# A change to a kernel

A Trainium2 kernel in raw Bass. Each change is traced through the code before it is run; then its result is given, and at the end why.

## The inputs

From the reference program:

~~~python
kernel_name = 'mk_gnn_resnorm_d4_gnn_r16_723f54'
~~~

The reference program's inputs, by name, type and shape:

~~~text
x: float32 [6250, 128]
src: int32 [100000]
dst: int32 [100000]
edge_attr_4: float32 [100000, 4]
edge_attr_8: float32 [100000, 8]
edge_weight: float32 [100000]
L0_gnn_l1_Wl: float32 [128, 128]
L0_gnn_l1_bl: float32 [128]
L0_gnn_l1_Wr: float32 [128, 128]
L0_gnn_l1_br: float32 [128]
L0_gnn_l1_att: float32 [128]
L0_gnn_l1_Wres: float32 [128, 128]
L0_gnn_l1_bias: float32 [128]
L0_gnn_l2_Wl: float32 [128, 128]
L0_gnn_l2_bl: float32 [128]
L0_gnn_l2_Wr: float32 [128, 128]
L0_gnn_l2_br: float32 [128]
L0_gnn_l2_att: float32 [128]
L0_gnn_l2_Wres: float32 [128, 128]
L0_gnn_l2_bias: float32 [128]
L1_gnn_W1: float32 [257, 128]
L1_gnn_b1: float32 [128]
L1_gnn_W2: float32 [128, 128]
L1_gnn_b2: float32 [128]
L1_gnn_U1: float32 [256, 128]
L1_gnn_c1: float32 [128]
L1_gnn_U2: float32 [128, 128]
L1_gnn_c2: float32 [128]
L2_gnn_W1_s: float32 [32, 32]
L2_gnn_W1_v: float32 [32, 32]
L2_gnn_mW0: float32 [8, 64]
L2_gnn_mb0: float32 [64]
L2_gnn_mW1: float32 [64, 64]
L2_gnn_mb1: float32 [64]
L2_gnn_mW2: float32 [64, 128]
L2_gnn_mb2: float32 [128]
L2_gnn_W2_s: float32 [64, 64]
L2_gnn_W2_v: float32 [64, 32]
L2_gnn_Ws_s: float32 [32, 32]
L2_gnn_Ws_v: float32 [32, 32]
L3_gnn_W1_w: float32 [128, 128]
L3_gnn_W1_b: float32 [128]
~~~

## The kernel

This version passes the check below. Parts that the changes do not touch are left out, as marked.

~~~python
from contextlib import ExitStack
import concourse.bass as bass
from concourse import mybir
P = 128
NODES = 6250
EDGES = 100000
D = 128
WINDOWS = -(-NODES // P)
NPAD = WINDOWS * P
GROUP = 4
UNROLL = 8
STEP = GROUP * UNROLL
BLOCKS = 7
TABLE = BLOCKS * P
TILES_B = -(-(EDGES // P + WINDOWS + 1) // STEP) * STEP
TILES_A = -(-(EDGES // P + 2 * WINDOWS + 1) // STEP) * STEP
# ... lines 17 to 28 left out
AX = mybir.AxisListType
assert TILES_A <= TABLE and NBATCH * BATCH == WINDOWS and COUNT_P * 800 == EDGES
def wait(eng, sem, value):
    if isinstance(value, int) and value <= 0:
        return
    eng.wait_ge(sem, value)
def uses(q, r, ring):
    return r * (UNROLL // ring) + q // ring
def run_groups(eng, groups, stages):
    last = max(lag for lag, _ in stages)
    def peeled(g):
        for lag, f in stages:
            if 0 <= g - lag < groups:
                f(g - lag, (g - lag) % UNROLL, (g - lag) // UNROLL)
    head = 2 * UNROLL
    for g in range(head):
        peeled(g)
    with eng.Fori(head // UNROLL, groups // UNROLL) as r:
        for q in range(UNROLL):
            for lag, f in stages:
                back = (lag - q + UNROLL - 1) // UNROLL if lag > q else 0
                f(r * UNROLL + (q - lag), (q - lag) % UNROLL, r - back)
    for g in range(groups, groups + last):
        peeled(g)
# ... lines 53 to 65 left out
def allocate(nc, ctx, t):
    def sb(name, shape, dt=F32):
        return ctx.enter_context(nc.sbuf_tensor(name, shape, dt))
    def dram(name, shape, dt=F32):
        return nc.dram_tensor(name, shape, dt, kind="Internal").ap()
# ... lines 71 to 76 left out
    t.offsets = {n: sb(f"offsets_{n}", [P, BLOCKS], I32) for n in ("A", "B", "Bprev", "ew", "ea4", "ea8")}
# ... lines 78 to 80 left out
    t.same = {x: sb(f"same_{x}", [P, TABLE]) for x in "AB"}
# ... lines 82 to 114 left out
def prepare_schedule(nc, t, x, src, dst, edge_weight, edge_attr_4, edge_attr_8):
    with nc.cleanup_on_exit(), ExitStack() as ctx:
        def sem(name):
            return nc.alloc_semaphore("ps" + "_" + name)
        def sb(name, shape, dt=F32):
            return ctx.enter_context(nc.sbuf_tensor("ps_" + name, shape, dt))
# ... lines 121 to 157 left out
        with nc.Block() as block:
# ... lines 159 to 203 left out
            def _(dve):
# ... lines 205 to 210 left out
                step(dve.tensor_scalar(t.ident[:, :], t.iota_f[:, :], t.iota_p[:, :], None, ALU.is_equal))
# ... lines 212 to 227 left out
                step(dve.memset(tile0["B"][:, 0:1], 0.0))
                step(dve.tensor_tensor_scan(tile0["B"][:, 1:], t.ones[:, 0:WINDOWS], tiles[:, :], 0.0, ALU.mult, ALU.add))
                step(dve.tensor_tensor(tile0["A"][:, :], tile0["B"][:, :], t.iota_f[:, 0:WINDOWS + 1], ALU.add))
                step(dve.scalar_tensor_tensor(out=shift["B"][:, :], in0=tiles[:, :], scalar=-float(P), in1=count[:, :],
                                              op0=ALU.mult, op1=ALU.add))
                step(dve.tensor_scalar(shift["A"][:, :], shift["B"][:, :], -float(P), None, ALU.add))
                step(dve.tensor_scalar(shift["A"][:, WINDOWS - 1:], shift["A"][:, WINDOWS - 1:], float(P), None, ALU.add))
                for k in "AB":
                    step(dve.tensor_scalar(last_f[k][:, :], tile0[k][:, 1:], -1.0, 0.0, ALU.add, ALU.max))
                    step(dve.tensor_copy(t.last_tile[k][:, :], last_f[k][:, :]))
                    for b in range(BLOCKS):
# ... lines 239 to 243 left out
                        if k == "A":
                            step(dve.tensor_scalar(junk[:, 0:WINDOWS], tile0["A"][:, 0:WINDOWS], tile, 0.0, ALU.is_equal, ALU.add,
# ... lines 246 to 249 left out
                    if k == "B":
                        step(dve.tensor_scalar(t.start["B"][:, :], pos[:, :], float(EDGE0), None, ALU.add))
# ... lines 252 to 259 left out
                step(dve.tensor_scalar(edge_f[:, :], t.start["B"][:, :], -1.0, None, ALU.add))
                step(dve.tensor_copy(t.offsets["Bprev"][:, :], edge_f[:, :]))
                for name, k in (("ew", 1), ("ea4", 4), ("ea8", 8)):
                    step(dve.tensor_scalar(edge_f[:, :], t.start["B"][:, :], -float(EDGE0), float(k), ALU.add, ALU.mult))
                    step(dve.tensor_copy(t.offsets[name][:, :], edge_f[:, :]))
def prepare_tables(nc, t):
    with nc.cleanup_on_exit(), ExitStack() as ctx:
        def sem(name):
            return nc.alloc_semaphore("pt" + "_" + name)
        def sb(name, shape, dt=F32):
            return ctx.enter_context(nc.sbuf_tensor("pt_" + name, shape, dt))
        src_i = {k: sb(f"src_i_{k}", [P, BLOCKS, P], I32) for k in "AB"}
        src_f = {k: sb(f"src_f_{k}", [P, BLOCKS, P]) for k in "AB"}
        width = {"A": P, "B": P + 2}
# ... lines 274 to 306 left out
        def gather(pool, out, source, name, b):
            return pool.indirect_dma_start(
                out=out, out_offset=None, in_=source.rearrange("(n o) -> n o", o=1),
                in_offset=bass.IndirectOffsetOnAxis(ap=t.offsets[name][:, b:b + 1], axis=0))
        with nc.Block() as block:
# ... lines 312 to 336 left out
            def _(dve):
# ... lines 338 to 346 left out
                f = dst_f["B"]
                step(dve.tensor_tensor(seg[:, :, :], f[:, :, 1:P + 1], f[:, :, 0:P], ALU.not_equal))
                step(dve.tensor_scalar(seg[:, :, :], seg[:, :, :], -BIG, None, ALU.mult))
                step(dve.tensor_tensor(last[:, :, :], f[:, :, 1:P + 1], f[:, :, 2:P + 2], ALU.is_equal))
                step(dve.scalar_tensor_tensor(out=last[:, :, :].rearrange("p b e -> p (b e)"), in0=last[:, :, :].rearrange("p b e -> p (b e)"),
                                              scalar=float(FAR), in1=rel["B"][:, :, :].rearrange("p b e -> p (b e)"), op0=ALU.mult, op1=ALU.add))
                dve.engine_nop().then_inc(s_ready, 1)
                dve.wait_ge(s_wrow, 64)
                for k in "AB":
                    step(dve.memset(t.same[k][:, 0:1], 0.0))
                    step(dve.tensor_tensor(t.same[k][:, 1:], wrow[k][:, 1:], wrow[k][:, 0:TABLE - 1], ALU.is_equal))
                step(dve.tensor_scalar(t.newwin[:, :], t.same["A"][:, :], -1.0, BIG, ALU.add, ALU.mult))
# ... lines 359 to 370 left out
def gather_rows(pool, t, sched, groups, table, width, slots, rows, s_rows_used, used_per_group, s_index, s_gathered, s_tick):
    def stage(g, q, r):
        wait(pool, s_gathered[q], 16 * GROUP * r)
        wait(pool, s_rows_used, (g - UNROLL + 1) * used_per_group)
        pool.sem_inc(s_tick, 1)
        pool.tensor_copy(slots[:, q, :], t.src[sched][:, bass.ds(g * GROUP, GROUP)]).then_inc(s_index, 1)
        wait(pool, s_index, g + 1)
        pool.sem_inc(s_tick, 1)
        for j in range(GROUP):
            pool.indirect_dma_start(out=rows[:, q, j, 0:width], out_offset=None, in_=table,
                                    in_offset=bass.IndirectOffsetOnAxis(ap=slots[:, q, j:j + 1], axis=0)).then_inc(s_gathered[q], 16)
    run_groups(pool, groups, [(0, stage)])
def load_windows(nc, sp, t, sched, g, table, out, sem):
    _, windows = nc.values_load_multi_w_load_instructions(
        t.window_row[sched][0:1, bass.ds(g * GROUP, GROUP)], engines=[mybir.EngineType.SP], min_val=0, max_val=WINDOWS - 1)
    for j in range(GROUP):
        sp.dma_start(out[:, j, :], table.rearrange("(w p) d -> w p d", p=P)[bass.ds(windows[j], 1)]
# ... lines 388 to 390 left out
def load_last(nc, sp, t, sched, b, slab, out, sem):
# ... lines 392 to 394 left out
    for w in range(BATCH):
        sp.dma_start(out[:, w, :], slab[bass.ds(tiles[w], 1)].rearrange("w p d -> p (w d)")).then_inc(sem, 16)
# ... lines 397 to 402 left out
        def sb(name, shape, dt=F32):
            return ctx.enter_context(nc.sbuf_tensor(f"an{layer}_" + name, shape, dt))
# ... lines 405 to 409 left out
        acc = sb("acc", [P, 2, BATCH, D + 1])
# ... lines 411 to 498 left out
                last.then_inc(s_wturn, 1)
                pe.wait_ge(s_wt, 1)
                for b in range(NBATCH):
                    p = b % 2
                    if layer == 0:
                        pe.wait_ge(s_in[p], 16 * (b // 2 + 1))
                    else:
                        pe.wait_ge(s_h, b + 1)
                    wait(pe, s_ht, b)
                    for w in range(BATCH):
                        last = pe.transpose(turned[:, w // 4, (w % 4) * P:(w % 4 + 1) * P], H[:, p, w, :], t.ident[:, :])
                    last.then_inc(s_turn, 1)
                    pe.wait_ge(s_ht, b + 1)
                    for w in range(BATCH):
                        n = b * BATCH + w
                        wait(pe, s_o, n - 3)
                        pe.matmul(prod[:, n % 4, 0:3 * P], HT[:, w, :], WT[:, :, :].rearrange("k m n -> k (m n)"),
                                  start=True, stop=True).then_inc(s_prod, 1)
def attention_sweep(nc, t, layer, att):
    groups = TILES_A // GROUP
    C = D + 1
    with nc.cleanup_on_exit(), ExitStack() as ctx:
        def sem(name):
            return nc.alloc_semaphore(f"as{layer}" + "_" + name)
        def sb(name, shape, dt=F32):
            return ctx.enter_context(nc.sbuf_tensor(f"as{layer}_" + name, shape, dt))
        def ps(name, shape):
            return ctx.enter_context(nc.psum_tensor(f"as{layer}_" + name, shape, F32))
        slots = sb("slots", [P, UNROLL, GROUP], I32)
        rows = sb("rows", [P, UNROLL, GROUP, C + 1])
        xr = sb("xr", [P, 4, GROUP, C])
        dst_row = sb("dst_row", [P, 4, GROUP * P])
        hot_t = sb("hot_t", [P, 4, GROUP, P])
        outside = sb("outside", [P, 2, GROUP, P])
        relu = sb("relu", [P, 2, GROUP, P])
        att_row = sb("att_row", [P, P])
        part = sb("part", [P, 2, GROUP])
        score = sb("score", [P, 4, GROUP])
# ... lines 537 to 543 stand in the diff
        score_row = ps("score_row", [P, GROUP, P])
        edge_max = ps("edge_max", [P, 512])
        total = ps("total", [P, 2, 512])
        s_att = sem("s_att")
        s_init = sem("s_init")
        s_tick = sem("s_tick")
        s_index = sem("s_index")
        s_pace = sem("s_pace")
        s_gathered = [sem(f"s_gathered{q}") for q in range(UNROLL)]
        s_window = [sem(f"s_window{q}") for q in range(4)]
        s_hot = sem("s_hot")
        s_z = sem("s_z")
        s_relu = sem("s_relu")
        s_outside = sem("s_outside")
        s_part = sem("s_part")
        s_score = sem("s_score")
        s_row = sem("s_row")
        s_tmax = sem("s_tmax")
        s_max = sem("s_max")
        s_emax = sem("s_emax")
        s_sub = sem("s_sub")
        s_args = sem("s_args")
        s_exps = sem("s_exps")
        s_weight = sem("s_weight")
        s_total = sem("s_total")
        s_acc = sem("s_acc")
        s_stored = [sem(f"s_stored{q}") for q in range(4)]
        def pair(ap, h):
            return ap[:, h, 0:2 * C]
        with nc.Block() as block:
            @block.gpsimd
            def _(pool):
                gather_rows(pool, t, "A", groups, t.xl[layer], C, slots, rows, s_total, 1, s_index, s_gathered, s_tick)
            @block.sync
            def _(sp):
                sp.dma_start(att_row[:, :], row(att)).then_inc(s_att, 16)
                def stage(g, q, r):
                    wait(sp, s_z, g - 3)
                    wait(sp, s_hot, g - 3)
                    load_windows(nc, sp, t, "A", g, t.xr[layer], xr[:, q % 4], s_window[q % 4])
                    sp.dma_start(dst_row[:, q % 4, :], t.dst_rows["A"].rearrange("(g j) e -> g (j e)", j=GROUP)[bass.ds(g, 1)]
                                 .to_broadcast([P, GROUP * P])).then_inc(s_window[q % 4], 16)
                run_groups(sp, groups, [(0, stage)])
                for q in range(4):
                    sp.wait_ge(s_stored[q], 16 * groups // 4)
            @block.scalar
            def _(act):
                def store(g, q, r):
                    wait(act, s_acc, GROUP * (g + 1))
                    act.dma_start(t.slab_att[layer][bass.ds(g * GROUP, GROUP)].rearrange("j p c -> p j c"), acc[:, q % 4]).then_inc(s_stored[q % 4], 16)
                def relu_z(g, q, r):
                    wait(act, s_z, g + 1)
                    wait(act, s_score, g - 1)
                    act.activation(relu[:, q % 2].rearrange("p (h j) d -> p h j d", h=2),
                                   z[:, q % 2, :, 0:2 * C].rearrange("p h (j c) -> p h j c", c=C)[:, :, :, 1:], ACT.Relu).then_inc(s_relu, 1)
                def outside_t(g, q, r):
                    wait(act, s_hot, g + 1)
                    wait(act, s_max, g - 1)
# ... lines 602 to 616 stand in the diff
                                         start=True, stop=True)
                    last.then_inc(s_emax, 1)
                def z_g(g, q, r):
                    wait(pe, s_gathered[q], 16 * GROUP * (r + 1))
                    wait(pe, s_window[q % 4], 16 * (GROUP + 1) * (uses(q, r, 4) + 1))
                    wait(pe, s_hot, g + 1)
                    wait(pe, s_relu, g - 1)
                    wait(pe, s_score, g - 1)
                    for h in range(2):
                        pe.matmul(pair(z[:, q % 2], h), t.ident[:, :], rows[:, q, 2 * h:2 * h + 2, 0:C], start=True, stop=False,
                                  skip_group_check=True)
                        for j in (2 * h, 2 * h + 1):
                            c = (j % 2) * C
                            last = pe.matmul(z[:, q % 2, h, c:c + C], hot_t[:, q % 4, j, :], xr[:, q % 4, j, :], start=False, stop=True,
                                             skip_group_check=True)
                    last.then_inc(s_z, 1)
                def total_g(g, q, r):
                    wait(pe, s_weight, g + 1)
                    wait(pe, s_acc, GROUP * g)
                    for j in range(GROUP):
                        last = pe.matmul(total[:, j // 2, (j % 2) * C:(j % 2 + 1) * C], weight[:, q % 2, j, :], rows[:, q, j, 1:C + 1],
                                         start=True, stop=True)
                    last.then_inc(s_total, 1)
                def score_row_g(g, q, r):
                    wait(pe, s_score, g + 1)
                    wait(pe, s_max, g)
                    for j in range(GROUP):
# ... lines 644 to 650 stand in the diff
                dve.memset(run_max[:, 0:1], -BIG)
                dve.memset(acc[:, 3, GROUP - 1, :], 0.0).then_inc(s_init, 1)
                dve.wait_ge(s_init, 1)
                dve.wait_ge(s_att, 16)
                dve.tensor_scalar(att_row[:, :], att_row[:, :], 0.8, None, ALU.mult).then_inc(s_init, 1)
                dve.wait_ge(s_init, 2)
                def max_g(g, q, r):
                    wait(dve, s_row, g + 1)
                    wait(dve, s_outside, g + 1)
                    dve.sem_inc(s_pace, 1)
                    for j in range(GROUP):
                        last = dve.tensor_tensor_reduce(outside[:, q % 2, j, :], score_row[:, j, :], outside[:, q % 2, j, :], 1.0, -BIG,
                                                        ALU.add, ALU.max, tile_max[:, q % 2, j:j + 1])
                    last.then_inc(s_tmax, 1)
                    wait(dve, s_tmax, g + 1)
                    dve.tensor_tensor_scan(run_max[:, bass.ds(g * GROUP + 1, GROUP)], t.newwin[:, bass.ds(g * GROUP, GROUP)],
                                           tile_max[:, q % 2, :], run_max[:, bass.ds(g * GROUP, 1)], ALU.add, ALU.max).then_inc(s_max, 1)
                def hot_g(g, q, r):
                    wait(dve, s_window[q % 4], 16 * (GROUP + 1) * (uses(q, r, 4) + 1))
                    wait(dve, s_emax, g - 3)
                    dve.tensor_scalar(hot_t[:, q % 4].rearrange("p j e -> p (j e)"), dst_row[:, q % 4, :], t.iota_p[:, :], None,
                                      ALU.is_equal).then_inc(s_hot, 1)
                def weight_g(g, q, r):
                    wait(dve, s_exps, g + 1)
# ... lines 675 to 681 stand in the diff
                    for j in range(GROUP):
                        last = dve.tensor_tensor_reduce(relu[:, q % 2, j, :], relu[:, q % 2, j, :], att_row[:, :], 1.0, 0.0,
                                                        ALU.mult, ALU.add, part[:, q % 2, j:j + 1])
                    last.then_inc(s_part, 1)
                    wait(dve, s_part, g + 1)
                    wait(dve, s_row, g - 3)
                    dve.tensor_tensor(score[:, q % 4, :].rearrange("p (h j) -> p h j", h=2), part[:, q % 2, :].rearrange("p (h j) -> p h j", h=2),
                                      z[:, q % 2, :, 0:2 * C].rearrange("p h (j c) -> p h j c", c=C)[:, :, :, 0],
                                      ALU.add).then_inc(s_score, 1)
                def args_g(g, q, r):
                    wait(dve, s_exps, g - 1)
                    wait(dve, s_max, g + 1)
                    dve.tensor_tensor(args[:, q % 2, GROUP:], run_max[:, bass.ds(g * GROUP, GROUP)], t.newwin[:, bass.ds(g * GROUP, GROUP)],
                                      ALU.add)
                    wait(dve, s_emax, g + 1)
                    dve.tensor_tensor(args[:, q % 2, 0:GROUP], score[:, q % 4, :], edge_max[:, (q % 2) * GROUP:(q % 2 + 1) * GROUP],
                                      ALU.subtract).then_inc(s_sub, 1)
                    wait(dve, s_sub, g + 1)
                    dve.tensor_scalar(args[:, q % 2, 0:GROUP], args[:, q % 2, 0:GROUP], 0.0, None, ALU.min)
                    dve.tensor_tensor(args[:, q % 2, GROUP:], args[:, q % 2, GROUP:], run_max[:, bass.ds(g * GROUP + 1, GROUP)],
                                      ALU.subtract).then_inc(s_args, 1)
                def acc_g(g, q, r):
                    wait(dve, s_total, g + 1)
                    wait(dve, s_stored[q % 4], 16 * uses(q, r, 4))
# ... lines 706 to 714 stand in the diff
    step(dve.tensor_scalar(mean, mean, 1.0 / D, None, ALU.mult))
    step(dve.tensor_tensor(y, y, bcast_last(mean, D), ALU.subtract))
    step(dve.tensor_tensor(square, y, y, ALU.mult))
    step(dve.tensor_reduce(var, square, AX.X, ALU.add))
    dve.tensor_scalar(var, var, 1.0 / D, EPS, ALU.mult, ALU.add).then_inc(s_var, 1)
    dve.wait_ge(s_sd, n)
    inverse_root(dve, step, var, dev, inv, tmp)
    step(dve.tensor_tensor(y, y, bcast_last(inv, D), ALU.mult))
def inverse_root(dve, step, value, root, inv, tmp):
    step(dve.reciprocal(inv, root))
    step(dve.tensor_tensor(tmp, inv, inv, ALU.mult))
    step(dve.tensor_tensor(tmp, tmp, value, ALU.mult))
    step(dve.tensor_scalar(tmp, tmp, -0.5, 1.5, ALU.mult, ALU.add))
    step(dve.tensor_tensor(inv, inv, tmp, ALU.mult))
def turn_batch(pe, t, bank, source):
    for w in range(BATCH):
        last = pe.transpose(bank[:, w // 4, (w % 4) * P:(w % 4 + 1) * P], source[:, w, :], t.ident[:, :])
    return last
def copy_batch(act, out, bank):
    act.activation(out[:, 0:4, :], bank[:, 0, :].rearrange("p (w n) -> p w n", w=4), ACT.Copy)
    return act.activation(out[:, 4:7, :], bank[:, 1, 0:3 * P].rearrange("p (w n) -> p w n", w=3), ACT.Copy)
def max_nodes(nc, t, W1, b1):
    with nc.cleanup_on_exit(), ExitStack() as ctx:
        def sem(name):
            return nc.alloc_semaphore("mn_" + name)
        def sb(name, shape, dt=F32):
            return ctx.enter_context(nc.sbuf_tensor("mn_" + name, shape, dt))
        W = sb("W", [P, 2, P])
        bias = sb("bias", [P, P])
        acc = sb("acc", [P, 2, BATCH, D + 1])
        res = sb("res", [P, 2, BATCH, D])
        x = sb("x", [P, 2, BATCH, D])
        y = sb("y", [P, 2, BATCH, D])
        square = sb("square", [P, BATCH, D])
        rec = sb("rec", [P, BATCH])
        stats = sb("stats", [P, 5, BATCH])
        yT = sb("yT", [P, BATCH, P])
# ... lines 752 to 818 left out
                    act.activation(stats[:, 2, :], stats[:, 1, :], ACT.Sqrt).then_inc(s_sd, 1)
                    act.wait_ge(s_turn, b + 1)
                    wait(act, s_prod, b * BATCH)
                    copy_batch(act, yT, turned).then_inc(s_yt, 1)
            @block.tensor
            def _(pe):
                pe.wait_ge(s_w, 32)
                for b in range(NBATCH):
                    pe.wait_ge(s_y, b + 1)
                    wait(pe, s_yt, b)
                    turn_batch(pe, t, turned, y[:, b % 2]).then_inc(s_turn, 1)
                    pe.wait_ge(s_yt, b + 1)
                    for w in range(BATCH):
                        n = b * BATCH + w
                        wait(pe, s_o, n - 3)
                        pe.matmul(prod[:, n % 4, 0:2 * D], yT[:, w, :], W[:, :, :].rearrange("p k n -> p (k n)"),
                                  start=True, stop=True).then_inc(s_prod, 1)
def max_sweep(nc, t, W1, W2):
    groups = TILES_B // GROUP
    E = GROUP * P
    with nc.cleanup_on_exit(), ExitStack() as ctx:
        def sem(name):
            return nc.alloc_semaphore("ms_" + name)
        def sb(name, shape, dt=F32):
            return ctx.enter_context(nc.sbuf_tensor("ms_" + name, shape, dt))
        def ps(name, shape):
            return ctx.enter_context(nc.psum_tensor("ms_" + name, shape, F32))
        slots = sb("slots", [P, UNROLL, GROUP], I32)
        rows = sb("rows", [P, UNROLL, GROUP, D])
        hb = sb("hb", [P, 4, GROUP, D])
        dst_row = sb("dst_row", [P, 4, E])
        seg_row = sb("seg_row", [P, 4, E])
        ew_row = sb("ew_row", [1, 4, E])
        W1c = sb("W1c", [1, D])
        W2_sb = sb("W2", [P, D])
        hot_t = sb("hot_t", [P, 2, GROUP, P])
        hidden_sb = sb("hidden", [P, 2, E])
        running = sb("running", [P, 2, E])
        edge_major = sb("edge_major", [P, 2, GROUP, P])
        pick = sb("pick", [P, 2, GROUP, P])
        degree = sb("degree", [P, 2, GROUP])
        acc = sb("acc", [P, 4, GROUP, D + 1])
        hidden = ps("hidden_ps", [P, 2, E])
        message = ps("message", [P, 2, E])
        turned = ps("turned", [P, 2, E])
        total = ps("total", [P, 2, GROUP, P])
        s_w = sem("s_w")
        s_init = sem("s_init")
        s_tick = sem("s_tick")
        s_index = sem("s_index")
        s_gathered = [sem(f"s_gathered{q}") for q in range(UNROLL)]
        s_window = [sem(f"s_window{q}") for q in range(4)]
        s_hot = sem("s_hot")
        s_degree = sem("s_degree")
        s_hidden = sem("s_hidden")
        s_relu = sem("s_relu")
        s_message = sem("s_message")
        s_running = sem("s_running")
        s_turned = sem("s_turned")
        s_edge = sem("s_edge")
        s_pick = sem("s_pick")
        s_total = sem("s_total")
        s_acc = sem("s_acc")
        s_summed = sem("s_summed")
        s_stored = [sem(f"s_stored{q}") for q in range(4)]
        LOADS = GROUP + 3
        with nc.Block() as block:
            @block.gpsimd
            def _(pool):
                gather_rows(pool, t, "B", groups, t.ha, D, slots, rows, s_hidden, 1, s_index, s_gathered, s_tick)
            @block.sync
            def _(sp):
                sp.dma_start(W1c[:, :], W1[2 * D:2 * D + 1, :]).then_inc(s_w, 16)
                sp.dma_start(W2_sb[:, :], W2).then_inc(s_w, 16)
                def stage(g, q, r):
                    k = q % 4
                    wait(sp, s_hidden, g - 3)
                    wait(sp, s_hot, g - 3)
                    wait(sp, s_running, g - 3)
                    load_windows(nc, sp, t, "B", g, t.hb, hb[:, k], s_window[k])
                    for out, table in ((dst_row, t.dst_rows["B"]), (seg_row, t.seg_rows)):
                        sp.dma_start(out[:, k, :], table.rearrange("(g j) e -> g (j e)", j=GROUP)[bass.ds(g, 1)]
                                     .to_broadcast([P, E])).then_inc(s_window[k], 16)
                    sp.dma_start(ew_row[:, k, :], t.ew_rows.rearrange("(g j) e -> g (j e)", j=GROUP)[bass.ds(g, 1)]).then_inc(s_window[k], 16)
                run_groups(sp, groups, [(0, stage)])
                for q in range(4):
                    sp.wait_ge(s_stored[q], 16 * groups // 4)
            @block.scalar
            def _(act):
                def store(g, q, r):
                    wait(act, s_acc, GROUP * (g + 1))
                    wait(act, s_summed, g + 1)
                    act.dma_start(t.slab_max[bass.ds(g * GROUP, GROUP)].rearrange("j p c -> p j c"), acc[:, q % 4]).then_inc(s_stored[q % 4], 16)
                def relu_g(g, q, r):
                    wait(act, s_hidden, g + 1)
                    wait(act, s_message, g - 1)
                    act.activation(hidden_sb[:, q % 2, :], hidden[:, q % 2, :], ACT.Relu).then_inc(s_relu, 1)
                def edge_g(g, q, r):
# ... lines 917 to 923 stand in the diff
                def message_g(g, q, r):
                    wait(pe, s_relu, g + 1)
                    wait(pe, s_running, g - 1)
                    pe.matmul(message[:, q % 2, :], W2_sb[:, :], hidden_sb[:, q % 2, :], start=True, stop=True).then_inc(s_message, 1)
                def hidden_g(g, q, r):
                    wait(pe, s_gathered[q], 16 * GROUP * (r + 1))
                    wait(pe, s_window[q % 4], 16 * LOADS * (uses(q, r, 4) + 1))
                    wait(pe, s_hot, g + 1)
                    wait(pe, s_relu, g - 1)
                    pe.matmul(hidden[:, q % 2, :], W1c[:, :], ew_row[:, q % 4, :], start=True, stop=False, skip_group_check=True)
                    for j in range(GROUP):
                        out = hidden[:, q % 2, j * P:(j + 1) * P]
                        pe.matmul(out, rows[:, q, j, :], t.ident[:, :], start=False, stop=False, skip_group_check=True)
                        last = pe.matmul(out, hb[:, q % 4, j, :], hot_t[:, q % 2, j, :], start=False, stop=True, skip_group_check=True)
                    last.then_inc(s_hidden, 1)
                def turn_g(g, q, r):
                    wait(pe, s_running, g + 1)
                    wait(pe, s_edge, g - 1)
                    for j in range(GROUP):
                        last = pe.transpose(turned[:, q % 2, j * P:(j + 1) * P], running[:, q % 2, j * P:(j + 1) * P], t.ident[:, :])
                    last.then_inc(s_turned, 1)
                def total_g(g, q, r):
                    wait(pe, s_pick, g + 1)
                    wait(pe, s_edge, g + 1)
                    wait(pe, s_acc, GROUP * (g - 1))
# ... lines 949 to 955 stand in the diff
                dve.memset(acc[:, 3, GROUP - 1, :], 0.0).then_inc(s_init, 1)
                dve.wait_ge(s_init, 1)
                def hot_g(g, q, r):
                    wait(dve, s_window[q % 4], 16 * LOADS * (uses(q, r, 4) + 1))
                    wait(dve, s_hidden, g - 1)
                    dve.tensor_scalar(hot_t[:, q % 2].rearrange("p j e -> p (j e)"), dst_row[:, q % 4, :], t.iota_p[:, :], None,
                                      ALU.is_equal).then_inc(s_hot, 1)
                    wait(dve, s_hot, g + 1)
                    dve.tensor_reduce(degree[:, q % 2, :], hot_t[:, q % 2], AX.X, ALU.add).then_inc(s_degree, 1)
                def running_g(g, q, r):
                    wait(dve, s_message, g + 1)
                    wait(dve, s_turned, g - 1)
                    wait(dve, s_running, g)
                    dve.tensor_tensor_scan(running[:, q % 2, :], seg_row[:, q % 4, :], message[:, q % 2, :],
                                           running[:, (q - 1) % 2, E - 1:E], ALU.add, ALU.max).then_inc(s_running, 1)
                def pick_g(g, q, r):
                    wait(dve, s_total, g - 1)
                    for j in range(GROUP):
                        last = dve.tensor_scalar(pick[:, q % 2, j, :], t.iota_f[:, :], t.lastrel[:, bass.ds(g * GROUP + j, 1)],
                                                 None, ALU.is_equal)
                    last.then_inc(s_pick, 1)
                def degree_g(g, q, r):
                    wait(dve, s_stored[q % 4], 16 * uses(q, r, 4))
                    wait(dve, s_degree, g + 1)
                    wait(dve, s_summed, g)
                    dve.tensor_tensor_scan(acc[:, q % 4, :, D], t.same["B"][:, bass.ds(g * GROUP, GROUP)], degree[:, q % 2, :],
                                           acc[:, (q - 1) % 4, GROUP - 1, D:], ALU.mult, ALU.add).then_inc(s_summed, 1)
                def acc_g(g, q, r):
                    wait(dve, s_total, g + 1)
                    wait(dve, s_stored[q % 4], 16 * uses(q, r, 4))
                    for j in range(GROUP):
                        before = acc[:, q % 4, j - 1, 0:D] if j else acc[:, (q - 1) % 4, GROUP - 1, 0:D]
# ... lines 988 to 994 stand in the diff
        def sem(name):
            return nc.alloc_semaphore("un_" + name)
        def sb(name, shape, dt=F32):
            return ctx.enter_context(nc.sbuf_tensor("un_" + name, shape, dt))
        U1_sb = sb("U1", [P, 2, D])
        U2_sb = sb("U2", [P, D])
        c1_col = sb("c1_col", [P, 1])
        c2_row = sb("c2_row", [P, D])
        b2_row = sb("b2_row", [P, D])
        WP = sb("WP", [P, 2, D])
        acc = sb("acc", [P, 2, BATCH, D + 1])
        x1 = sb("x1", [P, 2, BATCH, D])
        agg = sb("agg", [P, BATCH, D])
        deg = sb("deg", [P, 4, BATCH])
        has = sb("has", [P, BATCH])
        inT = sb("inT", [P, 2, BATCH, P])
        hidT = sb("hidT", [P, BATCH, P])
        y = sb("y", [P, 2, BATCH, D])
        square = sb("square", [P, BATCH, D])
        stats = sb("stats", [P, 5, BATCH])
        yT = sb("yT", [P, BATCH, P])
        O = sb("O", [P, 2, BATCH, 2 * D])
        left = ctx.enter_context(nc.psum_tensor("un_left", [P, 4, 512], F32))
        right = ctx.enter_context(nc.psum_tensor("un_right", [P, 4, 512], F32))
        s_zero = sem("s_zero")
        s_w = sem("s_w")
        s_scaled = sem("s_scaled")
        s_in = [sem(f"s_in{p}") for p in range(2)]
        s_dve = sem("s_dve")
        s_deg = sem("s_deg")
        s_root = sem("s_root")
        s_agg = sem("s_agg")
        s_turn = sem("s_turn")
        s_int = sem("s_int")
        s_hid = sem("s_hid")
        s_hidt = sem("s_hidt")
        s_upd = sem("s_upd")
# ... lines 1032 to 1042 left out
        with nc.Block() as block:
# ... lines 1044 to 1047 left out
            def _(sp):
# ... lines 1049 to 1059 left out
                def load(b):
                    p = b % 2
                    wait(sp, s_used, b - 1)
                    load_last(nc, sp, t, "B", b, t.slab_max, acc[:, p], s_in[p])
# ... lines 1064 to 1155 left out
def equi_sweep(nc, t, mW0, mb0, mW1, mb1, mW2, mb2):
    groups = TILES_B // GROUP
# ... lines 1158 to 1161 left out
    with nc.cleanup_on_exit(), ExitStack() as ctx:
        def sem(name):
            return nc.alloc_semaphore("es_" + name)
        def sb(name, shape, dt=F32):
            return ctx.enter_context(nc.sbuf_tensor("es_" + name, shape, dt))
        def ps(name, shape):
            return ctx.enter_context(nc.psum_tensor("es_" + name, shape, F32))
        slots = sb("slots", [P, UNROLL, GROUP], I32)
        rows = sb("rows", [P, UNROLL, GROUP, D])
# ... lines 1171 to 1185 left out
        acc = sb("acc", [P, 4, GROUP, M])
# ... lines 1187 to 1197 left out
        s_gathered = [sem(f"s_gathered{q}") for q in range(UNROLL)]
# ... lines 1199 to 1213 left out
        s_acc = sem("s_acc")
        s_stored = [sem(f"s_stored{q}") for q in range(4)]
        with nc.Block() as block:
            @block.gpsimd
            def _(pool):
                pool.memset(W0[:, :, :], 0.0).then_inc(s_zero, 1)
                gather_rows(pool, t, "B", groups, t.sv, D, slots, rows, s_msg, 1, s_index, s_gathered, s_tick)
            @block.sync
            def _(sp):
# ... lines 1223 to 1230 left out
                def store(g, q, r):
                    wait(sp, s_acc, GROUP * (g + 1))
                    sp.dma_start(t.slab_equi[bass.ds(g * GROUP, GROUP)].rearrange("j p c -> p j c"), acc[:, q % 4]).then_inc(s_stored[q % 4], 16)
                run_groups(sp, groups, [(0, store)])
                for q in range(4):
                    sp.wait_ge(s_stored[q], 16 * groups // 4)
            @block.scalar
            def _(act):
                act.wait_ge(s_w, 16 * 9)
                act.wait_ge(s_init, 1)
                def radial_g(g, q, r):
                    wait(act, s_turned, g - 1)
                    act.activation(radial[:, q % 2], t.ea8[:, bass.ds(g * GROUP, GROUP), :], ACT.Copy).then_inc(s_radial, 1)
# ... lines 1244 to 1255 left out
                def scaled_g(g, q, r):
                    wait(act, s_gathered[q], 16 * GROUP * (r + 1))
                    wait(act, s_msg, g - 1)
                    for j in range(GROUP):
                        last = act.activation(scaled[:, q % 2, j, :], rows[:, q, j, :], ACT.Copy,
                                              scale=t.ea4[:, bass.ds(g * GROUP + j, 1), 0])
                    last.then_inc(s_scaled, 1)
                run_groups(act, groups, [(3, hid1_g), (0, radial_g), (1, radial_t_g), (2, hid0_g), (3, scaled_g)])
            @block.tensor
            def _(pe):
                pe.wait_ge(s_w, 16 * 9)
                pe.wait_ge(s_init, 1)
                def turn_g(g, q, r):
# ... lines 1269 to 1289 left out
                def total_g(g, q, r):
                    wait(pe, s_pick, g + 1)
                    wait(pe, s_msg, g + 1)
                    wait(pe, s_acc, GROUP * g)
# ... lines 1294 to 1296 left out
                run_groups(pe, groups, [(0, turn_g), (1, h0_g), (2, h1_g), (3, weights_g), (4, total_g)])
            @block.vector
            def _(dve):
# ... lines 1300 to 1302 left out
                def pick_g(g, q, r):
                    wait(dve, s_total, g - 1)
                    for j in range(GROUP):
                        last = dve.tensor_scalar(pick[:, q % 2, j, :], t.iota_f[:, :], t.dstrel["B"][:, bass.ds(g * GROUP + j, 1)],
                                                 None, ALU.is_equal)
# ... lines 1308 to 1310 left out
                def msg_g(g, q, r):
                    k = q % 2
                    sh = t.ea4[:, bass.ds(g * GROUP, GROUP), 1:4].unsqueeze(3).to_broadcast([P, GROUP, 3, U])
# ... lines 1314 to 1334 left out
                def acc_g(g, q, r):
                    wait(dve, s_total, g + 1)
                    wait(dve, s_stored[q % 4], 16 * uses(q, r, 4))
                    for j in range(GROUP):
                        before = acc[:, q % 4, j - 1, :] if j else acc[:, (q - 1) % 4, GROUP - 1, :]
                        wait(dve, s_acc, g * GROUP + j)
                        dve.scalar_tensor_tensor(out=acc[:, q % 4, j, :], in0=before, scalar=t.same["B"][:, bass.ds(g * GROUP + j, 1)],
                                                 in1=total[:, j, :], op0=ALU.mult, op1=ALU.add).then_inc(s_acc, 1)
                run_groups(dve, groups, [(3, pick_g), (3, msg_g), (4, acc_g)])
def equi_nodes(nc, t, W2_s, W2_v):
# ... lines 1345 to 1347 left out
    with nc.cleanup_on_exit(), ExitStack() as ctx:
        def sem(name):
            return nc.alloc_semaphore("en_" + name)
        def sb(name, shape, dt=F32):
            return ctx.enter_context(nc.sbuf_tensor("en_" + name, shape, dt))
        WB = sb("WB", [P, 2, 5 * U])
        acc = sb("acc", [P, 2, BATCH, 2 * D])
# ... lines 1355 to 1383 left out
        with nc.Block() as block:
# ... lines 1385 to 1388 left out
            def _(sp):
# ... lines 1390 to 1394 left out
                def load(b):
# ... lines 1396 to 1398 left out
                    load_last(nc, sp, t, "B", b, t.slab_equi, acc[:, p], s_in[p])
# ... lines 1400 to 1473 left out
def norm_sweep(nc, t):
    groups = TILES_B // GROUP
    C = D + 1
    with nc.cleanup_on_exit(), ExitStack() as ctx:
        def sem(name):
            return nc.alloc_semaphore("ns_" + name)
        def sb(name, shape, dt=F32):
            return ctx.enter_context(nc.sbuf_tensor("ns_" + name, shape, dt))
        slots = sb("slots", [P, UNROLL, GROUP], I32)
        rows = sb("rows", [P, UNROLL, GROUP, C])
        pick = sb("pick", [P, 2, GROUP, P])
        acc = sb("acc", [P, 4, GROUP, C])
# ... lines 1486 to 1489 left out
        s_gathered = [sem(f"s_gathered{q}") for q in range(UNROLL)]
        s_pick = sem("s_pick")
        s_total = sem("s_total")
        s_acc = sem("s_acc")
        s_stored = [sem(f"s_stored{q}") for q in range(4)]
        with nc.Block() as block:
            @block.gpsimd
            def _(pool):
                gather_rows(pool, t, "B", groups, t.xd, C, slots, rows, s_total, 1, s_index, s_gathered, s_tick)
            @block.sync
            def _(sp):
                def store(g, q, r):
                    wait(sp, s_acc, GROUP * (g + 1))
                    sp.dma_start(t.slab_norm[bass.ds(g * GROUP, GROUP)].rearrange("j p c -> p j c"), acc[:, q % 4]).then_inc(s_stored[q % 4], 16)
                run_groups(sp, groups, [(0, store)])
                for q in range(4):
                    sp.wait_ge(s_stored[q], 16 * groups // 4)
            @block.tensor
            def _(pe):
                def total_g(g, q, r):
                    wait(pe, s_gathered[q], 16 * GROUP * (r + 1))
                    wait(pe, s_pick, g + 1)
                    wait(pe, s_acc, GROUP * (g - 1))
# ... lines 1513 to 1516 left out
                run_groups(pe, groups, [(0, total_g)])
            @block.vector
            def _(dve):
                dve.memset(acc[:, 3, GROUP - 1, :], 0.0).then_inc(s_init, 1)
                dve.wait_ge(s_init, 1)
                def pick_g(g, q, r):
                    wait(dve, s_total, g - 1)
                    for j in range(GROUP):
                        last = dve.tensor_scalar(pick[:, q % 2, j, :], t.iota_f[:, :], t.dstrel["B"][:, bass.ds(g * GROUP + j, 1)],
                                                 None, ALU.is_equal)
                    last.then_inc(s_pick, 1)
                def acc_g(g, q, r):
                    wait(dve, s_total, g + 1)
                    wait(dve, s_stored[q % 4], 16 * uses(q, r, 4))
                    for j in range(GROUP):
                        before = acc[:, q % 4, j - 1, :] if j else acc[:, (q - 1) % 4, GROUP - 1, :]
                        wait(dve, s_acc, g * GROUP + j)
                        dve.scalar_tensor_tensor(out=acc[:, q % 4, j, :], in0=before, scalar=t.same["B"][:, bass.ds(g * GROUP + j, 1)],
                                                 in1=total[:, q % 2, j // 2, (j % 2) * C:(j % 2 + 1) * C], op0=ALU.mult,
                                                 op1=ALU.add).then_inc(s_acc, 1)
                run_groups(dve, groups, [(0, pick_g), (1, acc_g)])
def norm_nodes(nc, t, W1_w, W1_b, out):
    C = D + 1
    with nc.cleanup_on_exit(), ExitStack() as ctx:
        def sem(name):
            return nc.alloc_semaphore("nn_" + name)
        def sb(name, shape, dt=F32):
            return ctx.enter_context(nc.sbuf_tensor("nn_" + name, shape, dt))
# ... lines 1545 to 1547 left out
        acc = sb("acc", [P, 2, BATCH, C])
# ... lines 1549 to 1572 left out
        with nc.Block() as block:
            @block.sync
            def _(sp):
                sp.dma_start(W[:, :], W1_w).then_inc(s_w, 16)
                sp.dma_start(bias[:, :], row(W1_b)).then_inc(s_w, 16)
                def load(b):
                    p = b % 2
                    wait(sp, s_used, b - 1)
                    load_last(nc, sp, t, "B", b, t.slab_norm, acc[:, p], s_in[p])
# ... lines 1582 to 1669 left out
def kernel(**inputs):
# ... lines 1671 to 1675 left out
    arrays, args = {}, {}
    for name in _INS:
        a = _np.ascontiguousarray(inputs[name])
        arrays[f"in_{name}_dram"] = a
        args[name] = nc.dram_tensor(f"in_{name}_dram", a.shape, _mybir.dt.from_np(a.dtype), kind="ExternalInput").ap()
# ... lines 1681 to 1684 left out
    graph_layers(nc, args, *outs)
# ... lines 1686 to 1688 left out
~~~

## The check

Each version is built for the chip and then run in the instruction-level simulator with its race detector on. The run must end, and the outputs must be finite and agree with the reference within bounds. A version can fail by a data race, a semaphore race, a deadlock, NaN or inf, wrong values, a read of memory that it has not written, or a refusal by the build. The simulator fills memory that was never written with NaN and refuses most reads of bytes that still belong to an earlier tile.

## Change 1, to the kernel above

~~~diff
--- before.py
+++ after.py
@@ -537,7 +537,7 @@
         tile_max = sb("tile_max", [P, 2, GROUP])
         run_max = sb("run_max", [P, TILES_A + 1])
         args = sb("args", [P, 2, 2 * GROUP])
-        exps = sb("exps", [P, 2, 2 * GROUP])
+        exps = sb("exps", [P, 4, 2 * GROUP])
         weight = sb("weight", [P, 2, GROUP, P])
         acc = sb("acc", [P, 4, GROUP, C])
         z = ps("z", [P, 2, 2, 512])
@@ -602,15 +602,15 @@
                     act.activation(outside[:, q % 2], hot_t[:, q % 4], ACT.Copy, scale=BIG, bias=-BIG).then_inc(s_outside, 1)
                 def exps_g(g, q, r):
                     wait(act, s_args, g + 1)
-                    wait(act, s_acc, GROUP * (g - 1))
-                    act.activation(exps[:, q % 2, :], args[:, q % 2, :], ACT.Exp).then_inc(s_exps, 1)
-                run_groups(act, groups, [(4, store), (0, relu_z), (0, outside_t), (2, exps_g)])
+                    wait(act, s_acc, GROUP * (g - 3))
+                    act.activation(exps[:, q % 4, :], args[:, q % 2, :], ACT.Exp).then_inc(s_exps, 1)
+                run_groups(act, groups, [(7, store), (1, relu_z), (2, outside_t), (4, exps_g)])
             @block.tensor
             def _(pe):
                 pe.wait_ge(s_init, 1)
                 def edge_max_g(g, q, r):
                     wait(pe, s_max, g + 1)
-                    wait(pe, s_sub, g - 1)
+                    wait(pe, s_sub, g)
                     for j in range(GROUP):
                         o = (q % 2) * GROUP + j
                         last = pe.matmul(edge_max[:, o:o + 1], hot_t[:, q % 4, j, :], run_max[:, bass.ds(g * GROUP + (j + 1), 1)],
@@ -644,7 +644,7 @@
                         last = pe.matmul(score_row[:, j, :], score[:, q % 4, j:j + 1].to_broadcast([P, P]), t.ident[:, :],
                                          start=True, stop=True)
                     last.then_inc(s_row, 1)
-                run_groups(pe, groups, [(2, edge_max_g), (0, z_g), (3, total_g), (1, score_row_g)])
+                run_groups(pe, groups, [(1, z_g), (2, score_row_g), (3, edge_max_g), (5, total_g)])
             @block.vector
             def _(dve):
                 dve.memset(rows[:, :, :, C:C + 1], 1.0)
@@ -675,7 +675,7 @@
                     wait(dve, s_total, g - 1)
                     for j in range(GROUP):
                         last = dve.tensor_scalar(weight[:, q % 2, j, :], t.iota_f[:, :], t.dstrel["A"][:, bass.ds(g * GROUP + j, 1)],
-                                                 exps[:, q % 2, j:j + 1], ALU.is_equal, ALU.mult)
+                                                 exps[:, q % 4, j:j + 1], ALU.is_equal, ALU.mult)
                     last.then_inc(s_weight, 1)
                 def score_g(g, q, r):
                     wait(dve, s_relu, g + 1)
@@ -706,9 +706,9 @@
                     for j in range(GROUP):
                         before = acc[:, q % 4, j - 1, :] if j else acc[:, (q - 1) % 4, GROUP - 1, :]
                         wait(dve, s_acc, g * GROUP + j)
-                        dve.scalar_tensor_tensor(out=acc[:, q % 4, j, :], in0=before, scalar=exps[:, q % 2, GROUP + j:GROUP + j + 1],
+                        dve.scalar_tensor_tensor(out=acc[:, q % 4, j, :], in0=before, scalar=exps[:, q % 4, GROUP + j:GROUP + j + 1],
                                                  in1=total[:, j // 2, (j % 2) * C:(j % 2 + 1) * C], op0=ALU.mult, op1=ALU.add).then_inc(s_acc, 1)
-                run_groups(dve, groups, [(2, max_g), (0, hot_g), (3, weight_g), (1, score_g), (2, args_g), (3, acc_g)])
+                run_groups(dve, groups, [(3, max_g), (4, args_g), (5, weight_g), (0, hot_g), (6, acc_g), (1, score_g)])
 def normalise(dve, step, y, stats, square, s_var, s_sd, n):
     mean, var, dev, inv, tmp = (stats[:, i, :] for i in range(5))
     step(dve.tensor_reduce(mean, y, AX.X, ALU.add))
@@ -917,7 +917,7 @@
                     wait(act, s_turned, g + 1)
                     wait(act, s_total, g - 1)
                     act.activation(edge_major[:, q % 2].rearrange("p j e -> p (j e)"), turned[:, q % 2, :], ACT.Copy).then_inc(s_edge, 1)
-                run_groups(act, groups, [(4, store), (0, relu_g), (2, edge_g)])
+                run_groups(act, groups, [(6, store), (1, relu_g), (4, edge_g)])
             @block.tensor
             def _(pe):
                 pe.wait_ge(s_w, 32)
@@ -949,7 +949,7 @@
                     for j in range(GROUP):
                         last = pe.matmul(total[:, q % 2, j, :], pick[:, q % 2, j, :], edge_major[:, q % 2, j, :], start=True, stop=True)
                     last.then_inc(s_total, 1)
-                run_groups(pe, groups, [(1, message_g), (0, hidden_g), (2, turn_g), (3, total_g)])
+                run_groups(pe, groups, [(1, hidden_g), (2, message_g), (4, turn_g), (5, total_g)])
             @block.vector
             def _(dve):
                 dve.memset(running[:, 1, E - 1:E], 0.0)
@@ -988,7 +988,7 @@
                         wait(dve, s_acc, g * GROUP + j)
                         dve.scalar_tensor_tensor(out=acc[:, q % 4, j, 0:D], in0=before, scalar=t.same["B"][:, bass.ds(g * GROUP + j, 1)],
                                                  in1=total[:, q % 2, j, :], op0=ALU.mult, op1=ALU.add).then_inc(s_acc, 1)
-                run_groups(dve, groups, [(0, hot_g), (1, running_g), (1, degree_g), (2, pick_g), (3, acc_g)])
+                run_groups(dve, groups, [(3, running_g), (0, hot_g), (1, degree_g), (4, pick_g), (6, acc_g)])
 def update_nodes(nc, t, b2, U1, c1, U2, c2, W1_s, W1_v, Ws_s, Ws_v):
     inv = 1.0 / 32 ** 0.5
     with nc.cleanup_on_exit(), ExitStack() as ctx:
~~~

### Trace

1. The hunks in order.
 - `exps` goes from 2 to 4 slots.
 - `exps_g` uses slot `q % 4` and waits `s_acc` at `GROUP * (g - 3)`. The ACT lags of the attention sweep become store 7, relu_z 1, outside_t 2, exps_g 4.
 - `edge_max_g` waits `s_sub` at `g` instead of `g - 1`.
 - The PE lags become z 1, score_row 2, edge_max 3, total 5.
 - `weight_g` and `acc_g` read `exps[:, q % 4, ...]`.
 - The DVE list becomes max 3, args 4, weight 5, hot 0, acc 6, score 1.
 - In `max_sweep`, ACT becomes store 6, relu 1, edge 4; PE becomes hidden 1, message 2, turn 4, total 5; DVE becomes running 3, hot 0, degree 1, pick 4, acc 6.

2. `run_groups` with larger lags. The head is 16 peeled trips. In the loop with q=0 and lag 7, `back = (7+7)//8 = 1`, the slot is `(0-7)%8 = 1`, and the group is 8r-7 = 8(r-1)+1, which is consistent. The tail runs `groups` to `groups + 6`, enough for lag 7. Index arithmetic holds.

3. `exps` with four slots. `exps_g(g)` overwrites group g-4. Its readers are `weight_g(g-4)` and `acc_g(g-4)`. `s_acc >= 4(g-3)` means all four increments of `acc_g(g-4)` have come, and that accumulation depends on `s_total`, hence on `s_weight`. All readers use `q % 4`. Growth is 64 bytes per partition. Closed. `args` still has two slots, held by `wait(dve, s_exps, g - 1)`.

4. Is the single `edge_max` bank safe from PE writing while DVE reads? `edge_max_g(g)` waits `s_sub >= g`, the completion of the subtract of group g-1, the only reader of that bank. `args_g(g)` waits `s_emax >= g+1` before its read. The Trainium skill's PSUM page makes any two engines on the same bank and quadrant a collision, even at disjoint columns. With max now ahead of args in a DVE trip, the tightened wait supplies that order.

5. Same-engine dependence on `run_max`. The scan of group g starts from column 4g, written by scan g-1. `args_g(g-1)` with its `s_max` wait now comes after `max_g(g)` on the queue, so does a wait still cover it? `max_g(g)` waits `s_row >= g+1`, and `score_row_g(g)` has `wait(pe, s_max, g)`, so scan g-1 completed. Closed.

6. Other attention slots at DVE trip T.
 - `hot_g(T)` waits `s_emax >= T-3`; `edge_max_g(T-4)` is on PE trip T-1, and follows `max_g(T-4)` and hence outside T-4. Four `hot_t` slots suffice.
 - `score` slot T-5 is released by `s_row >= T-4` and by `args_g(T-5)`, which finished its read through its own `s_sub` wait.
 - `z` and `relu` keep their two-slot waits.

7. Does the attention pipeline hang?
 - `max_g(T-3)` needs score_row T-3 on PE trip T-1 and outside T-3 on ACT trip T-1.
 - PE trip T-1 ends with total T-6, needing weight T-6 and acc T-7, both on DVE trip T-1.
 - `args_g(T-4)` needs edge_max T-4, PE trip T-1, which needs max T-4 and args T-5, both DVE trip T-1.
 - `weight_g(T-5)` needs exps T-5 on ACT trip T-1, which needs args T-5 from DVE trip T-1.
 - `acc_g(T-6)` needs total T-6 from PE trip T-1 and store T-10 from ACT trip T-3.
 - `score_g(T-1)` needs relu T-1, ACT trip T, which needs z T-1, first on PE trip T. The store ahead of it on ACT, group T-7, needs acc T-7 from DVE trip T-1.
 - Pool's gather of group T needs total T-8 from PE trip T-3, while z T is on PE trip T+1.
 No cycle appears.

8. `max_sweep`, running, hot and pick. `running_g(T-3)` needs message T-3, PE trip T-1, and turned T-5 through `wait(dve, s_turned, g - 1)`, that is turn of group T-5 on PE trip T-1, which needs running T-5 from DVE trip T-2. `seg_row` reload of group T waits `s_running >= T-3`, running T-4, DVE trip T-1, before hot T in trip T. `hot_g(T)` waits `s_hidden >= T-1`, hidden T-2 on PE trip T-1. These advance.

9. `max_sweep`, degree and the `acc` ring. `acc` has four slots. `degree_g` writes column D of `acc[:, q % 4]`, after `wait(dve, s_stored[q % 4], 16 * uses(q, r, 4))`. Its lag stays 1, while `acc_g` moves from lag 3 to lag 6 and `store` to lag 6. Can the degree write of group g get its slot back from group g-4?
 - Groups 0 to 3: `uses` is 0, so the wait is skipped; degree runs at trips 1 to 4.
 - Trip 5: the DVE order is running of group 2, hot of group 5, degree of group 4, pick of group 1; acc of group -1 is skipped.
 - Degree of group 4: q=4, r=0, `uses(4, 0, 4) = 0*2 + 4//4 = 1`, so the wait is `s_stored[0] >= 16`.
 - The increment comes from `store(0)`, the first use of slot 0. It has `wait(act, s_acc, GROUP * (g + 1))`, that is `s_acc >= 4`.
 - The first four `s_acc` increments come only from `acc_g(0)`, which has lag 6 and so sits at DVE trip 6.

10. Could anything let trip 6 start? `acc_g(0)` is later in the same DVE instruction stream than the wait of `degree_g(4)`. The Trainium skill's PSUM page states that the VectorE queue is strict FIFO, so nothing behind the wait passes it. No other line increments `s_stored[0]`. In general degree g is at trip g+1 and acc g-4 at trip g+2. Before the change acc g-4 was at trip g-1, ahead of it. DVE therefore stands at `s_stored[0] >= 16`, ACT stands at `s_acc >= 4` in `store(0)`, and PE and Pool run dry behind them.

11. Remaining check. `degree` has two slots: hot of group T writes the slot that degree_g(T-2) read in the previous trip on the same engine, in unchanged relative order. It does not alter the finding.

12. Forecast: the attention sweep's edits close, including the riskiest one, the shared `edge_max` bank. In `max_sweep` the distance of five trips between degree and acc exceeds the four `acc` slots, and the cycle degree 4 → store 0 → acc 0 → degree 4 exists on every schedule. The run should stop without ending at trip 5 of that sweep.

Verdict before the run: it deadlocks (chance of passing: 2 in 100).

### Result

The version deadlocked.

~~~text
DeadlockException: Deadlock detected!
simulate(): machine quiescent with 5 timeline(s) still parked — deadlock:
  Core 0: DVE waits for ACT, ACT waits for DVE.
  The program has branches, so an instruction said to be still to come may never run.
  Core 0: DVE is stuck at I-17022 (EventSemaphore, just before kernel.py:981): ms_s_stored0 (Sem128) is 0 and must be >= 16. ACT I-15919 (DMACopy, kernel.py:911) would add 16, but comes 1 instruction after I-15918, where ACT is stuck; 5 more instructions would add to it.
  Core 0: ACT is stuck at I-15918 (EventSemaphore, just before kernel.py:911): ms_s_acc (Sem126) is 0 and must be >= 4. DVE I-17047 (TensorScalarPtr, kernel.py:989) would add 1, but comes 17 instructions after I-17022, where DVE is stuck; 95 more instructions would add to it.
  Core 0: SP is stuck at I-14721 (TensorLoad, kernel.py:384): ms_s_running (Sem121) is 3 and must be >= 4. DVE I-17031 (TensorScalarPtr, kernel.py:969) would add 1, but comes 7 instructions after I-17022, where DVE is stuck; 20 more instructions would add to it.
  Core 0: PL is stuck at I-14014 (EventSemaphore, just before kernel.py:376): ms_s_hidden (Sem118) is 6 and must be >= 7. PE I-16329 (Matmult, kernel.py:937) would add 1, but comes 15 instructions after I-16312, where PE is stuck; 17 more instructions would add to it.
  Core 0: PE is stuck at I-16312 (EventSemaphore, just before kernel.py:950): ms_s_pick (Sem124) is 1 and must be >= 2. DVE I-17027 (TensorScalarPtr, kernel.py:974) would add 1, but comes 5 instructions after I-17022, where DVE is stuck; 22 more instructions would add to it.
~~~

## Trying a fix

Steps 9 and 10 found this fault: DVE's unmet `ms_s_stored0` >= 16 is the wait of `degree_g(4)`, and ACT's `ms_s_acc` >= 4 is `store(0)`, needing `acc_g(0)` behind DVE's wait. Degree must move beside `acc_g` at lag 6; its scratch then needs slots for seven live groups.

~~~diff
--- before.py
+++ after.py
@@ -857,5 +857,5 @@
         edge_major = sb("edge_major", [P, 2, GROUP, P])
         pick = sb("pick", [P, 2, GROUP, P])
-        degree = sb("degree", [P, 2, GROUP])
+        degree = sb("degree", [P, UNROLL, GROUP])
         acc = sb("acc", [P, 4, GROUP, D + 1])
         hidden = ps("hidden_ps", [P, 2, E])
@@ -962,5 +962,5 @@
                                       ALU.is_equal).then_inc(s_hot, 1)
                     wait(dve, s_hot, g + 1)
-                    dve.tensor_reduce(degree[:, q % 2, :], hot_t[:, q % 2], AX.X, ALU.add).then_inc(s_degree, 1)
+                    dve.tensor_reduce(degree[:, q, :], hot_t[:, q % 2], AX.X, ALU.add).then_inc(s_degree, 1)
                 def running_g(g, q, r):
                     wait(dve, s_message, g + 1)
@@ -979,5 +979,5 @@
                     wait(dve, s_degree, g + 1)
                     wait(dve, s_summed, g)
-                    dve.tensor_tensor_scan(acc[:, q % 4, :, D], t.same["B"][:, bass.ds(g * GROUP, GROUP)], degree[:, q % 2, :],
+                    dve.tensor_tensor_scan(acc[:, q % 4, :, D], t.same["B"][:, bass.ds(g * GROUP, GROUP)], degree[:, q, :],
                                            acc[:, (q - 1) % 4, GROUP - 1, D:], ALU.mult, ALU.add).then_inc(s_summed, 1)
                 def acc_g(g, q, r):
@@ -989,5 +989,5 @@
                         dve.scalar_tensor_tensor(out=acc[:, q % 4, j, 0:D], in0=before, scalar=t.same["B"][:, bass.ds(g * GROUP + j, 1)],
                                                  in1=total[:, q % 2, j, :], op0=ALU.mult, op1=ALU.add).then_inc(s_acc, 1)
-                run_groups(dve, groups, [(3, running_g), (0, hot_g), (1, degree_g), (4, pick_g), (6, acc_g)])
+                run_groups(dve, groups, [(3, running_g), (0, hot_g), (4, pick_g), (6, degree_g), (6, acc_g)])
 def update_nodes(nc, t, b2, U1, c1, U2, c2, W1_s, W1_v, Ws_s, Ws_v):
     inv = 1.0 / 32 ** 0.5
~~~

Degree of group g now runs at trip g+6, and `acc_g(g-4)` at trip g+2, so `store(g-4)` can finish first. Hot of group T writes `degree` slot T % 8, last read for group T-8 at trip T-2. The scratch grows by 96 bytes per partition. ACT's `store` gets `s_summed` in the same DVE trip as `s_acc`, so no new cycle appears. The remaining risk is a race further on that the deadlock hid. Chance of passing: 90 in 100.

The patched version passed the check.

The patched version passed, which bears out the cycle in `max_sweep`; it was not run on a chip. The patch cures it: every acc slot's store can now finish before the next degree write into it. It gives up the early degree write, and keeps the change's other lags. The try's "must" is too strong: `acc_g(g-4)` runs on trip g+2, so `degree_g` at a lag from 3 to 5 would come after it too, with fewer live scratch slots. Those lags were not tried. A deeper `acc` ring with its `s_stored` list, leaving degree at lag 1, is another place to mend and was not tried.

## Why change 1 failed

A wait on a ring slot's release can end only if the slot's previous owner is released by work that is not behind that wait. Before the change, `acc_g` at lag 3 put `acc_g(g-4)` on DVE trip g-1, ahead of `degree_g(g)`.

A chip would hang too (not run): the code's wait cycle holds there, the Trainium skill's PSUM page gives VectorE and ScalarE strict FIFO queues, and its hang page lists unsatisfiable waits as a cause.

The trace in hindsight. Step 9 decided it, with the cycle closed in step 10.

One slip, harmless: step 4 says "With max now ahead of args in a DVE trip". `max_g` already stood ahead of `args_g` in the old list, both at lag 2; what is new is that max of group g+1 precedes args of group g. The order it draws from `wait(pe, s_sub, g)` still stands.

The attention-sweep doubts of steps 3 to 7 are settled for the simulator: the patched version keeps those edits untouched.

With degree at lag 6, the reuse of its scratch needs no wait of its own. `degree_g(g-7)` runs on trip g-1, and its wait on `s_summed` there asks for g-7, so the read of group g-8 has completed before `hot_g(g)` writes that slot.

To carry over. When a software pipeline's lags change, take every wait on a ring slot's release and follow, through all the queues, what the release by the slot's previous group needs. None of that work may stand behind the wait in the waiting queue, or behind another wait that depends on it. Here `store` is on another engine, and what stood behind the wait was the `acc_g` that it needs. A release on the same or a later trip of another queue is no fault by itself.
